# A change to a kernel

A Trainium2 kernel in raw Bass. Each change is traced through the code before it is run; then its result is given, and at the end why.

## The inputs

The reference program's inputs, by name, type and shape:

~~~text
x: float32 [384, 1024]
src: int32 [6528]
dst: int32 [6528]
edge_type_5: int32 [6528]
L0_gnn_edge_type_weights: float32 [4]
L0_gnn_wq: float32 [1024, 1024]
L0_gnn_bq: float32 [1024]
L0_gnn_wk: float32 [1024, 1024]
L0_gnn_bk: float32 [1024]
L0_gnn_wv: float32 [1024, 1024]
L0_gnn_bv: float32 [1024]
L0_gnn_wiq: float32 [1024, 1024]
L0_gnn_biq: float32 [1024]
L0_gnn_wik: float32 [1024, 1024]
L0_gnn_bik: float32 [1024]
L0_gnn_wiv: float32 [1024, 1024]
L0_gnn_biv: float32 [1024]
L0_gnn_wo: float32 [1024, 1024]
L0_gnn_bo: float32 [1024]
~~~

## The kernel

This version passes the check below. Parts that the changes do not touch are left out, as marked.

~~~python
from contextlib import ExitStack
import numpy as np
import concourse.bass as bass
from concourse import mybir
F32 = mybir.dt.float32
F32R = mybir.dt.float32r
F16 = mybir.dt.float16
BF16 = mybir.dt.bfloat16
I32 = mybir.dt.int32
ALU = mybir.AluOpType
ACT = mybir.ActivationFunctionType
P = 128
N = 384
F = 1024
H = 16
D = F // H
NT = N // P
KT = F // P
PAIRS = H // 2
E = 6528
ET = E // P
EG = 4
GROUPS = -(-ET // EG)
DST_ROW = 64
NW = 3 + 3 + 1
SLABS = NW * KT
HALF = 512
LAST_SPLIT = 5
QUARTER = 256
GS = F // HALF
KS = KT // GS
RAW = 3
RING = 4
AHEAD = RING - 1
EPS = 1e-5
LOW = -3.0e38
SCALE = 1.0 / float(np.sqrt(D))
UNWRITTEN = -1.0
assert SCALE == 0.125 and H * D == F and ET * P == E
V0, VV0, Q0, QK0, O0 = 0, KT, 2 * KT, 4 * KT, 6 * KT
BQ, BK, BV, BIQ, BIK, BIV = (n * KT for n in range(6))
WARM = [18, 3, 0]
UNITS_FROM = 2
STEPS = 3 * KT
FIRST_STEPS = 20
ROW_BLOCKS = N // D
CHAIN = (NT + ET) // 2
LATE = CHAIN - NT
UNIT_ORDER = [6, 0, 7, 1, 8, 2, 9, 3, 10, 4, 11, 5, 12]
assert 2 * CHAIN == NT + ET and LATE == 6 * EG and sorted(UNIT_ORDER) == list(range(GROUPS))
LO_ALL = QK0 + 2 + AHEAD
SLABS_OF_STEP = [((37 + 2 * j,), (38 + 2 * j,)) for j in range(PAIRS - 1)]
LAST_SLABS = [51, 52, 53, 54, 55]
assert [s for step in SLABS_OF_STEP for part in step for s in part] + LAST_SLABS == list(range(LO_ALL, SLABS))
def tiles_of(group):
    return range(group * EG, min((group + 1) * EG, ET))
def gat_kernel(nc, slabs, x, edge_cols, edge_rows, edge_weights, biases, bo, out):
    with ExitStack() as ctx:
        def sb(name, shape, dt):
            return ctx.enter_context(nc.sbuf_tensor(name, shape, dt))
        def sem(name):
            return ctx.enter_context(nc.semaphore(name))
# ... lines 63 to 70 left out
        raw = sb("raw", [P, RAW, F], F32)
        w_hi = sb("w_hi", [P, RING, F], F32R)
# ... lines 73 to 82 left out
        bias = sb("bias", [P, 6 * KT], F32)
# ... lines 84 to 102 left out
        stats = sb("stats", [P, NT, 2, 6], F32)
        mean_var = sb("mean_var", [P, NT, 2], F32)
        minus_half = sb("minus_half", [P, NT], F32)
        rstd = sb("rstd", [P, NT], F32)
        shift = sb("shift", [P, NT], F32)
        neg_max = sb("neg_max", [P, 2, 2 * NT], F32)
        row_sum = sb("row_sum", [P, 2, 2 * NT], F32)
# ... lines 110 to 115 left out
        def prob_part(c):
            return prob_flat[:, c * NT * N:(c + 1) * NT * N].rearrange("p (t n) -> p t n", n=N)
# ... lines 118 to 124 left out
        cells = [nc.dram_tensor(f"cells{c}", (N * N + P, 1), F32) for c in range(2)]
        key_rows = nc.dram_tensor("key_rows", (1, E), F32)
        def key_copy(pos):
            (flat, first), n = [
                (prob_flat, 27), (prob_flat, 31), (spare, 0), (work, 0), (work, 4), (work, 8), (prob_flat, 19),
                (prob_flat, 23), (prob_flat, 3), (prob_flat, 7), (prob_flat, 11), (prob_flat, 15), (prob_flat, 0)
            ][pos], len(tiles_of(UNIT_ORDER[pos])) * P
            return flat[:, first * P:first * P + n]
        def cell_rows(c):
            return cells[c][0:N * N, :].rearrange("(t p n) a -> p t (n a)", p=P, n=N)
        banks = ctx.enter_context(nc.psum_tensor("banks", [P, 8, HALF], F32))
        bank = [banks[:, i, :] for i in range(8)]
        h_bank = bank[0:6] + bank[7:8]
        tile_bank = bank[6:8]
        v2_bank = [bank[3:6], bank[0:3]]
        cut = HALF + HALF // 2
        out_pieces = [(0, n, slice(0, HALF), bank[b][:, :]) for n, b in enumerate((4, 5, 2))]
        out_pieces += [(1, n, slice(HALF, F), bank[b][:, :]) for n, b in enumerate((3, 0))]
        out_pieces += [(1, 2, slice(HALF, cut), bank[1][:, 0:cut - HALF]), (1, 2, slice(cut, F), bank[6][:, 0:F - cut])]
        out_rest = bank[1][:, cut - HALF:HALF]
        edges_in, rows_in, small_in, y_in = sem("edges_in"), sem("rows_in"), sem("small_in"), sem("y_in")
        ew_in = sem("ew_in")
        x_in = [[sem(f"x_in{t}_{b}") for b in range(2)] for t in range(NT)]
        slab_in = [sem(f"slab_in{r}") for r in range(RAW)]
        const_step, iota_ok, above_ok = sem("const_step"), sem("iota_ok"), sem("above_ok")
        dump_ok, ident_ok, fill_ok = sem("dump_ok"), sem("ident_ok"), sem("fill_ok")
# ... lines 151 to 155 left out
        scattered = [sem(f"scattered{c}") for c in range(2)]
        mask_in = sem("mask_in")
        sp_step, sp_in, sp_exp, sp_ln, sp_ok = sem("sp_step"), sem("sp_in"), sem("sp_exp"), sem("sp_ln"), sem("sp_ok")
        mask_step, mask_ok = sem("mask_step"), sem("mask_ok")
        stats_step, stats_agg, eps_ok, rstd_ok, shift_ok, h_ok = (
            sem("stats_step"), sem("stats_agg"), sem("eps_ok"), sem("rstd_ok"), sem("shift_ok"), sem("h_ok"))
        h_step, h_last_ok = sem("h_step"), sem("h_last_ok")
        h_turned, h_hi, h_lo = sem("h_turned"), sem("h_hi"), sem("h_lo")
        half_hi, half_lo, early_hi, second_lo = sem("half_hi"), sem("half_lo"), sem("early_hi"), sem("second_lo")
        second_hi = sem("second_hi")
        slab_hi, slab_lo, slab_lo_dve, slab_used = sem("slab_hi"), sem("slab_lo"), sem("slab_lo_dve"), sem("slab_used")
        tile_hi, tile_lo, bias_ok = sem("tile_hi"), sem("tile_lo"), sem("bias_ok")
        v2_done, v2_hi, v2_lo = sem("v2_done"), sem("v2_hi"), sem("v2_lo")
        score_done, masked = sem("score_done"), sem("masked")
        exp_done, inv_ok, prob_ok = sem("exp_done"), sem("inv_ok"), sem("prob_ok")
        pt_done, pt_done_high = sem("pt_done"), sem("pt_done_high")
        pt_hi_ok, pt_lo_ok = sem("pt_hi_ok"), sem("pt_lo_ok")
        head_done, half_ok, head_sum, head_hi, head_lo = (
            sem("head_done"), sem("half_ok"), sem("head_sum"), sem("head_hi"), sem("head_lo"))
        y_ok, out_done, out_ok, stored = sem("y_ok"), sem("out_done"), sem("out_ok"), sem("stored")
        rest_ok = sem("rest_ok")
        halves_done = sem("halves_done")
        def h_turned_at(k, t):
            return h_bank[k][:, t * P:(t + 1) * P] if k < KT - 1 else bank[t][:, N:N + P]
        def h_all(k):
            return h_bank[k][:, 0:N] if k < KT - 1 else banks[:, 0:NT, N:N + P]
        def as_turned(a, k):
            return a[:, k, :] if k < KT - 1 else a[:, k, :].rearrange("p (t m) -> p t m", m=P)
        def score_place(n):
            return (0, 2, 0)[n]
        def head_bank(pair):
            return bank[6:8] if pair < PAIRS - 1 else bank[0:2]
        def turn_place(pair, m):
            return (6, 2, 0)[m] if pair < PAIRS - 2 else (2, 0, 2)[m]
        def in_blocks(a):
            return a.rearrange("p (b d) -> p b d", d=D)
        def prob_chunk(j, n, x):
            return prob[:, j % 2, n, :, x, :]
        def turned(pair, m):
            at = turn_place(pair, m)
            return banks[:, at:at + 2, 0:2 * NT * D].rearrange("p x (n d) -> p n x d", d=D)
        def as_turned_probs(pt, m):
            return pt[:, 2 * m:2 * m + 2, :].rearrange("p b (n x d) -> p (b n) x d", x=2, d=D)
        block = ctx.enter_context(nc.Block())
        def tile_place(t):
            if t < KT:
                return b_hi[:, t, :], b_lo[:, t, :], bias[:, BV + t:BV + t + 1], tile_bank[t % 2]
            if t < 3 * KT:
                j = t - KT
                hi, lo = (b_hi, b_lo) if j < KT else (c_hi, c_lo)
                return hi[:, j % KT, :], lo[:, j % KT, :], bias_qk[:, j // 2, j % 2:j % 2 + 1], tile_bank[t % 2]
            pair, x = (t - 3 * KT) // 2, t % 2
            hi, lo, b = [(q2_hi, q2_lo, BIQ), (k2_hi, k2_lo, BIK)][x]
            return hi[:, :], lo[:, :], bias[:, b + pair:b + pair + 1], bank[pair_place(pair) + x]
        def pair_place(pair):
            return 6 if pair == 1 else 4
        def slabs_done(t):
            return t + 1 if t < KT else t + KT + 1 if t < 3 * KT else QK0 + 2 * ((t - 3 * KT) // 2 + 1)
        def slab_loads(s):
            if Q0 <= s < QK0:
                return [(raw[:, s % RAW, :], slabs[Q0 + (s - Q0) // 2 + KT * (s % 2)])]
            if QK0 <= s < O0:
                first, half = s - s % 2, slice(s % 2 * D, (s % 2 + 1) * D)
                return [(raw[rows_of(x)[0], s % RAW, :], slabs[first + x, half, :]) for x in range(2)]
            return [(raw[:, s % RAW, :], slabs[s])]
        def loads_through(s):
            return sum(len(slab_loads(r)) for r in range(s % RAW, s + 1, RAW))
        def raw_place(s):
            if Q0 <= s < QK0:
                return raw[:, s % RAW, :].rearrange("p (k a d) -> p a k d", a=2, d=D)
            return raw[:, s % RAW, :]
        def split_place(s):
            j = s - O0 - KS
            if Q0 <= s < QK0:
                first = (s - s % 2) % RING
                return tuple(a[:, first:first + 2, :].rearrange("p a (k x d) -> p a k x d", x=2, d=D)[:, :, :, s % 2, :]
                             for a in (w_hi, w_lo))
            if j < 0:
                return w_hi[:, s % RING, :], w_lo[:, s % RING, :]
            hi, lo = (b_hi, b_lo) if j < 3 else (c_hi, c_lo)
            part = slice(j % 3 * F, (j % 3 + 1) * F)
            return tuple(a[:, :, :].rearrange("p k n -> p (k n)")[:, part] for a in (hi, lo))
        def used_place(s):
            return (w_hi[:, s % RING, :], w_lo[:, s % RING, :]) if Q0 <= s < QK0 else split_place(s)
        def last_of(s):
            return s + 1 - s % 2 if Q0 <= s < QK0 else s
        def wait_split_place(eng, s):
            if s >= O0 + KS:
                eng.wait_ge(slab_used, O0)
            elif s >= RING:
                eng.wait_ge(slab_used, last_of(s) - RING + 1)
        def lo_by_vector(s):
            return 2 <= s < LO_ALL
        def lo_count(s):
            return sum(lo_by_vector(r) == lo_by_vector(s) for r in range(s + 1))
        def wait_lo(eng, s):
            eng.wait_ge(slab_lo_dve if lo_by_vector(s) else slab_lo, lo_count(s))
        def pairs_of(g):
            return slice(g * PAIRS // GS, (g + 1) * PAIRS // GS)
        def v2_from(g, t, half, x):
            part, _ = rows_of(half)
            return v2_bank[g][t][part, :].rearrange("p (a b d) -> p a b d", b=2, d=D)[:, :, x, :]
        def chunk_at(j, n, x):
            return 6 * j + 2 * n + x
        def turn_at(pair, m):
            return NT * pair + m
        def x_loads(t, queue):
            if t < NT - 1:
                return [(queue, slice(queue * HALF, (queue + 1) * HALF))]
            return [(b, slice(queue * HALF + b * QUARTER, queue * HALF + (b + 1) * QUARTER)) for b in range(2)]
        def x_part(t, b):
            if t < NT - 1:
                return x_sb[:, t, b * HALF:(b + 1) * HALF]
            return x_sb[:, t, :].rearrange("p (a b c) -> p a b c", a=2, b=2)[:, :, b, :]
        def rows_of(h):
            own = (h % 2) * D
            return slice(own, own + D), slice(D - own, 2 * D - own)
        @block.sync
        def _(sp_eng):
# ... lines 275 to 277 left out
            def load_keys(pos):
                unit = UNIT_ORDER[pos]
                part = key_rows[0:1, unit * EG * P:(unit * EG + len(tiles_of(unit))) * P]
                sp_eng.dma_start(key_copy(pos), part.to_broadcast([P, len(tiles_of(unit)) * P])).then_inc(
                    keys_in[pos], 16)
            for s in range(SLABS):
# ... lines 284 to 289 left out
                for into, source in slab_loads(s):
                    sp_eng.dma_start(into, source).then_inc(slab_in[s % RAW], 16)
                if s == 1:
                    sp_eng.dma_start(ew[:], edge_weights.rearrange("(a n) -> a n", a=1).to_broadcast([P, 4])).then_inc(
                        ew_in, 16)
                    sp_eng.dma_start(bias[:], biases).then_inc(small_in, 16)
                    for i in range(2):
                        sp_eng.dma_start(rows_i[:, i, :], edge_rows[i * DST_ROW:i * DST_ROW + ET, :]).then_inc(rows_in, 16)
# ... lines 298 to 324 left out
            sp_eng.wait_ge(stored, 16 * len(out_pieces))
        @block.gpsimd
        def _(pool):
            nc.gpsimd.iota(iota, pattern=[[1, N]], base=0, channel_multiplier=0,
                           allow_small_or_imprecise_dtypes=True).then_inc(iota_ok, 1)
            nc.gpsimd.memset(above[:], 1.0).then_inc(const_step, 1)
            nc.gpsimd.memset(ident[:], 0.0).then_inc(const_step, 1)
            nc.gpsimd.memset(minus_half[:], -0.5).then_inc(const_step, 1)
            nc.gpsimd.iota(dump[:], pattern=[[0, ET]], base=N * N, channel_multiplier=1,
                           allow_small_or_imprecise_dtypes=True).then_inc(dump_ok, 1)
            for t in range(NT):
                nc.gpsimd.iota(self_cell[:, t:t + 1], pattern=[[0, 1]], base=t * P * (N + 1),
                               channel_multiplier=N + 1).then_inc(dump_ok, 1)
            pool.wait_ge(const_step, 3)
            nc.gpsimd.affine_select(out=above[:], in_=above[:], compare_op=ALU.is_gt, fill=0.0,
                                    base=0, pattern=[[1, P]], channel_multiplier=-1).then_inc(above_ok, 1)
            nc.gpsimd.affine_select(out=ident[:], in_=ident[:], compare_op=ALU.not_equal, fill=1.0,
                                    base=0, pattern=[[-1, P]], channel_multiplier=1).then_inc(ident_ok, 1)
            for c in range(2):
                nc.gpsimd.memset(prob_part(c), (LOW, UNWRITTEN)[c]).then_inc(fill_ok, 1)
            for t in range(NT):
                pool.wait_ge(stats_step, 2 * t + 1)
                left_sum = stats[:, t, 0, 2:3]
                nc.gpsimd.tensor_scalar(left_sum, left_sum, EPS * F, 0.0, ALU.add, ALU.add).then_inc(eps_ok, 1)
                pool.wait_ge(stats_agg, t + 1)
                nc.gpsimd.tensor_tensor(rstd[:, t:t + 1], mean_var[:, t, 1:2], minus_half[:, 0:1],
                                        ALU.pow).then_inc(rstd_ok, 1)
            def split_lo(s):
                hi, lo = split_place(s)
                if s == 1:
                    pool.wait_ge(second_hi, 1)
                    nc.gpsimd.tensor_tensor(lo[:, 0:HALF], raw[:, s, 0:HALF], hi[:, 0:HALF].bitcast(F32),
                                            ALU.subtract).then_inc(second_lo, 1)
                    pool.wait_ge(slab_hi, 1)
                    nc.gpsimd.tensor_tensor(lo[:, HALF:F], raw[:, s, HALF:F], hi[:, HALF:F].bitcast(F32),
                                            ALU.subtract).then_inc(slab_lo, 1)
                    return
                pool.wait_ge(slab_hi, s)
                nc.gpsimd.tensor_tensor(lo, raw[:, s % RAW, :], hi.bitcast(F32), ALU.subtract).then_inc(slab_lo, 1)
            def pair_lo_part(pair):
                pool.wait_ge(head_hi, pair + 1)
                nc.gpsimd.tensor_tensor(a_lo[:, pair, :], head_out, a_hi[:, pair, :].bitcast(F32),
                                        ALU.subtract).then_inc(head_lo, 1)
            pool.wait_ge(early_hi, 1)
            nc.gpsimd.tensor_tensor(w_lo[:, 0, HALF:F], raw[:, 0, HALF:F], w_hi[:, 0, HALF:F].bitcast(F32),
                                    ALU.subtract).then_inc(slab_lo, 1)
            def scatter(i, c):
                if i == 0:
                    pool.wait_ge(filled, 32)
                    pool.wait_ge(sp_ok, 1)
                    pool.wait_ge(dump_ok, 1 + NT)
                else:
                    pool.wait_ge(scattered[c], 16 * i)
                if c == 0 and i < NT:
                    nc.gpsimd.indirect_dma_start(
                        out=cells[0][:, :], out_offset=bass.IndirectOffsetOnAxis(ap=self_cell[:, i:i + 1], axis=0),
                        in_=sp[:, 1, 3:4], in_offset=None).then_inc(scattered[0], 16)
                    return
                t = i - NT if c == 0 else LATE + i
                pool.wait_ge(value_ok, 1)
                pool.wait_ge(cell_ok, UNIT_ORDER.index(t // EG) + 1)
                nc.gpsimd.indirect_dma_start(
                    out=cells[c][:, :], out_offset=bass.IndirectOffsetOnAxis(ap=cell[:, t:t + 1], axis=0),
                    in_=value[:, t:t + 1], in_offset=None).then_inc(scattered[c], 16)
            split_lo(1)
            pool.wait_ge(rows_in, 32)
            nc.gpsimd.tensor_copy(rows, rows_i).then_inc(rows_ok, 1)
            pool.wait_ge(rows_ok, 1)
            nc.gpsimd.tensor_scalar(key_row, rows[:, 0, :], float(N), 0.0, ALU.mult, ALU.add).then_inc(rows_ok, 1)
            pool.wait_ge(rows_ok, 2)
            nc.gpsimd.tensor_tensor(key_row, key_row, rows[:, 1, :], ALU.add).then_inc(key_row_ok, 1)
            done = 0
            while done < 2 * CHAIN:
                scatter(done // 2, done % 2)
                done += 1
            for c in range(2):
                pool.wait_ge(scattered[c], 16 * CHAIN)
                pool.dma_start((mask, mask_late)[c], cell_rows(c)).then_inc(mask_in, 16)
            def norm_part(j, n):
                for x in range(2):
                    c = 2 * n + x
                    pool.wait_ge(inv_ok, 3 * j + n + 1)
                    nc.gpsimd.tensor_scalar(prob_chunk(j, n, x), prob_chunk(j, n, x),
                                            row_inv[:, j % 2, c:c + 1], 1.0, ALU.mult, ALU.mult).then_inc(prob_ok, 1)
            for j in range(PAIRS - 1):
                first, second = SLABS_OF_STEP[j]
# ... lines 411 to 415 left out
                    norm_part(j, n)
                for s in second:
                    split_lo(s)
            last = PAIRS - 1
            norm_part(last, 0)
            norm_part(last, 1)
            pair_lo_part(last - 2)
            norm_part(last, 2)
            for s in LAST_SLABS:
                split_lo(s)
        @block.scalar
        def _(act):
            def split_hi(s):
                act.wait_ge(slab_in[s % RAW], 16 * loads_through(s))
                wait_split_place(act, s)
                nc.scalar.activation(split_place(s)[0], raw_place(s), ACT.Copy).then_inc(slab_hi, 1)
            def tile_hi_part(t):
                hi, _, b, psum = tile_place(t)
                act.wait_ge(slab_used, slabs_done(t))
                if t == KT:
                    act.wait_ge(bias_ok, 4)
                nc.scalar.activation(hi, psum[:, 0:N], ACT.Identity, bias=b).then_inc(tile_hi, 1)
            def bias_parts():
                for x, b in enumerate((BQ, BK)):
                    own, _ = rows_of(x)
                    for half in range(2):
                        part, _ = rows_of(half)
                        nc.scalar.activation(bias_qk[own, :, half], bias[part, b:b + KT], ACT.Copy).then_inc(bias_ok, 1)
            def v2_hi_part(g, ts):
                for t in ts:
                    if t < NT - 1:
                        act.wait_ge(v2_done, g * (NT - 1) + t + 1)
                    else:
                        act.wait_ge(slab_used, VV0 + (g + 1) * KS)
                    for half in range(2):
                        for x in range(2):
                            own, _ = rows_of(x)
                            nc.scalar.activation(v2[own, 2 * t + half, pairs_of(g), x, :], v2_from(g, t, half, x),
                                                 ACT.Copy).then_inc(v2_hi, 1)
            def first_slab_hi():
                half = slice(0, HALF)
                act.wait_ge(slab_in[0], 16)
                nc.scalar.activation(w_hi[:, 0, half], raw[:, 0, half], ACT.Copy).then_inc(half_hi, 1)
            def scale_last(part):
                nc.scalar.activation(x_sb[:, NT - 1, part], x_sb[:, NT - 1, part], ACT.Copy,
                                     scale=rstd[:, NT - 1:NT]).then_inc(h_ok, 1)
            for t in range(NT):
                for b, part in x_loads(t, 1):
                    act.dma_start(x_sb[:, t, part], x[t * P:(t + 1) * P, part]).then_inc(x_in[t][b], 16)
            for t in range(NT):
                if t == NT - 1:
                    first_slab_hi()
                if t < NT - 1:
                    act.wait_ge(shift_ok, t + 1)
                    nc.scalar.activation(x_sb[:, t, :], x_sb[:, t, :], ACT.Relu, scale=rstd[:, t:t + 1],
                                         bias=shift[:, t:t + 1]).then_inc(h_ok, 1)
                else:
                    act.wait_ge(h_step, 1)
                    act.wait_ge(rstd_ok, NT)
                    for part in (slice(0, P), slice(P, HALF)):
                        scale_last(part)
            for k in range(KT):
                if k == KT - 1:
                    act.wait_ge(h_lo, NT)
                act.wait_ge(h_turned, 1 if k == 0 else min(k + 1 + KT // 2, KT))
                nc.scalar.activation(as_turned(a_hi, k), h_all(k), ACT.Copy).then_inc(h_hi, 1)
                if k == KT - 3:
                    act.wait_ge(slab_in[1], 16)
                    nc.scalar.activation(w_hi[:, 1, 0:HALF], raw[:, 1, 0:HALF], ACT.Copy).then_inc(second_hi, 1)
            nc.scalar.activation(w_hi[:, 1, HALF:F], raw[:, 1, HALF:F], ACT.Copy).then_inc(slab_hi, 1)
            for s in range(2, AHEAD):
                split_hi(s)
            act.wait_ge(sp_in, 1)
            nc.scalar.activation(sp[:, 2, :], sp[:, 1, :], ACT.Exp).then_inc(sp_exp, 1)
            act.wait_ge(small_in, 16)
            for s in range(QK0 + 2):
                if s < 2:
                    tile_hi_part(s)
                if Q0 <= s < QK0 and s % 2 == 1:
                    tile_hi_part(s - KT)
                split_hi(s + AHEAD)
                if s < VV0:
                    if s >= 2:
                        tile_hi_part(s)
                    if s == 0:
                        act.wait_ge(sp_exp, 1)
                        nc.scalar.activation(sp[:, 3, :], sp[:, 2, :], ACT.Ln, bias=1.0).then_inc(sp_ln, 1)
                    if s == 2:
                        act.wait_ge(sp_ln, 1)
                        nc.scalar.activation(sp[:, 2, 0:3], minus_half[:], ACT.Exp).then_inc(sp_exp, 1)
                elif s < Q0:
# ... lines 507 to 518 left out
            def pair_hi_part(pair):
                act.wait_ge(head_sum, 2 * pair + 2)
                nc.scalar.activation(a_hi[:, pair, :], head_out, ACT.Copy).then_inc(head_hi, 1)
            def exp_part(j, n):
                for x in range(2):
                    c = 2 * n + x
                    act.wait_ge(masked, chunk_at(j, n, x) + 1)
                    nc.scalar.activation(prob_chunk(j, n, x), prob_chunk(j, n, x), ACT.Exp, scale=-1.0,
                                         bias=neg_max[:, j % 2, c:c + 1],
                                         accum_out=row_sum[:, j % 2, c:c + 1]).then_inc(exp_done, 1)
            def pt_hi_part(pair, m):
                both = pair * ROW_BLOCKS + 2 * m + 2
                act.wait_ge(pt_done, both)
                act.wait_ge(pt_done_high, both)
                if pair >= 1:
                    act.wait_ge(head_done, pair)
                nc.scalar.activation(as_turned_probs(pt_hi, m), turned(pair, m), ACT.Copy).then_inc(pt_hi_ok, 1)
            def half_part(pair):
                act.wait_ge(head_done, pair + 1)
                b = BIV + pair
                for x in range(2):
                    own, other = rows_of(x)
                    nc.scalar.activation(half_sum[own, :], head_bank(pair)[x][other, 0:N], ACT.Identity,
                                         bias=bias[own, b:b + 1]).then_inc(half_ok, 1)
            for j in range(PAIRS - 1):
                first, second = SLABS_OF_STEP[j]
# ... lines 545 to 576 left out
            pair_hi_part(last)
            split_hi(LAST_SLABS[4])
        @block.vector
        def _(dve):
            def edge_keys():
                dve.wait_ge(edges_in, 16)
                nc.vector.tensor_copy(cols[:], cols_i[:, 0:2, :]).then_inc(edge_step, 1)
                nc.vector.tensor_scalar(type3[:], cols_i[:, 2, :], 3, None, ALU.add).then_inc(edge_step, 1)
                dve.wait_ge(edge_step, 2)
                nc.vector.scalar_tensor_tensor(key[:], cols[:, 0, :], float(N), cols[:, 1, :],
                                               op0=ALU.mult, op1=ALU.add).then_inc(edge_step, 1)
                nc.vector.tensor_scalar(cls_e[:], type3[:], 3, None, ALU.bitwise_and).then_inc(edge_step, 1)
                dve.wait_ge(dump_ok, 1)
                dve.wait_ge(edge_step, 4)
                nc.vector.tensor_tensor(key_dump[:], key[:], dump[:], ALU.subtract).then_inc(edge_step, 1)
            def edge_sign():
                dve.wait_ge(ew_in, 16)
                nc.vector.tensor_scalar(sp[:, 0, :], ew[:], -1.0, None, ALU.mult).then_inc(sp_step, 1)
                nc.vector.tensor_scalar(sp[:, 4, :], ew[:], 0.0, None, ALU.max).then_inc(sp_step, 1)
                dve.wait_ge(sp_step, 1)
                nc.vector.tensor_tensor(sp[:, 1, :], sp[:, 0, :], ew[:], ALU.min).then_inc(sp_in, 1)
            def shift_part(t):
                dve.wait_ge(rstd_ok, t + 1)
                nc.vector.scalar_tensor_tensor(shift[:, t:t + 1], mean_var[:, t, 0:1], -1.0, rstd[:, t:t + 1],
                                               op0=ALU.mult, op1=ALU.mult).then_inc(shift_ok, 1)
            def edge_unit_later(pos):
                tiles = tiles_of(UNIT_ORDER[pos])
                dve.wait_ge(keys_in[pos], 16)
                dve.wait_ge(above_ok, 1)
                for i, t in enumerate(tiles):
                    turn = pos * EG + i
                    if turn >= 2:
                        dve.wait_ge(later_ok, turn - 1)
                    nc.vector.scalar_tensor_tensor(
                        junk[:, turn % 2, :], key_copy(pos)[:, i * P:(i + 1) * P], key[:, t:t + 1], above[:],
                        op0=ALU.is_equal, op1=ALU.mult, accum_out=later[:, t:t + 1]).then_inc(later_ok, 1)
            def edge_unit_cells(pos):
                tiles = tiles_of(UNIT_ORDER[pos])
                a, b = tiles[0], tiles[-1] + 1
                dve.wait_ge(later_ok, min(pos * EG + EG, ET))
                nc.vector.scalar_tensor_tensor(live[:, a:b], later[:, a:b], 0.0, key_dump[:, a:b],
                                               op0=ALU.is_equal, op1=ALU.mult).then_inc(live_ok, 1)
                dve.wait_ge(live_ok, pos + 1)
                nc.vector.tensor_tensor(cell[:, a:b], live[:, a:b], dump[:, a:b], ALU.add).then_inc(cell_ok, 1)
            def edge_unit(pos):
                edge_unit_later(pos)
                edge_unit_cells(pos)
            def edge_values():
                dve.wait_ge(sp_ln, 1)
                dve.wait_ge(sp_step, 2)
                nc.vector.tensor_tensor(sp[:, 0, :], sp[:, 3, :], sp[:, 4, :], ALU.add).then_inc(sp_step, 1)
                dve.wait_ge(sp_step, 3)
                nc.vector.tensor_scalar(sp[:, 1, :], sp[:, 0, :], 1.0 / SCALE, None, ALU.mult).then_inc(sp_ok, 1)
                dve.wait_ge(sp_ok, 1)
                nc.vector.tensor_scalar(value_part[:, 0, :], cls_e[:], 0.0, sp[:, 1, 0:1], ALU.is_equal,
                                        ALU.mult).then_inc(value_step, 1)
                for c in range(1, 4):
                    last, into = value_part[:, (c - 1) % 2, :], value if c == 3 else value_part[:, c % 2, :]
                    dve.wait_ge(value_step, 2 * c - 1)
                    nc.vector.tensor_scalar(live[:], cls_e[:], float(c), sp[:, 1, c:c + 1], ALU.is_equal,
                                            ALU.mult).then_inc(value_step, 1)
                    dve.wait_ge(value_step, 2 * c)
                    nc.vector.tensor_tensor(into[:, :], live[:], last, ALU.add).then_inc(
                        value_step if c < 3 else value_ok, 1)
                dve.wait_ge(value_ok, 1)
            for t in range(NT):
                for b in range(2):
                    dve.wait_ge(x_in[t][b], 16 if t < NT - 1 else 32)
                    nc.vector.bn_stats(stats[:, t, b, :], x_part(t, b)).then_inc(stats_step, 1)
                    if t >= 1 and b == 0:
                        shift_part(t - 1)
                dve.wait_ge(stats_step, 2 * (t + 1))
                dve.wait_ge(eps_ok, t + 1)
                nc.vector.bn_aggr(mean_var[:, t, :], stats[:, t, :, :]).then_inc(stats_agg, 1)
            dve.wait_ge(stats_agg, NT)
            for b in range(2):
                h_last = x_sb[:, NT - 1, b * HALF:(b + 1) * HALF]
                nc.vector.tensor_scalar(h_last, h_last, mean_var[:, NT - 1, 0:1], 0.0, ALU.subtract,
                                        ALU.max).then_inc(h_step, 1)
            dve.wait_ge(rstd_ok, NT)
            dve.wait_ge(h_step, 2)
            nc.vector.tensor_scalar(h_last, h_last, rstd[:, NT - 1:NT], None, ALU.mult).then_inc(h_last_ok, 1)
            dve.wait_ge(half_hi, 1)
            nc.vector.tensor_tensor(w_lo[:, 0, 0:HALF], raw[:, 0, 0:HALF], w_hi[:, 0, 0:HALF].bitcast(F32),
                                    ALU.subtract).then_inc(half_lo, 1)
            dve.wait_ge(slab_in[0], 16)
            nc.vector.tensor_copy(w_hi[:, 0, HALF:F], raw[:, 0, HALF:F]).then_inc(early_hi, 1)
            def tile_lo_part(t):
                hi, lo, b, psum = tile_place(t)
                dve.wait_ge(tile_hi, t + 1)
                nc.vector.scalar_tensor_tensor(lo, psum[:, 0:N], b, hi.bitcast(F32),
                                               op0=ALU.add, op1=ALU.subtract).then_inc(tile_lo, 1)
            def v2_lo_part(g, ts):
                for t in ts:
                    dve.wait_ge(v2_hi, 4 * (g * NT + t + 1))
                    for half in range(2):
                        for x in range(2):
                            own, _ = rows_of(x)
                            nc.vector.tensor_tensor(v2[own, 2 * t + half, pairs_of(g), 1 - x, :], v2_from(g, t, half, x),
                                                    v2[own, 2 * t + half, pairs_of(g), x, :].bitcast(F32),
                                                    ALU.subtract).then_inc(v2_lo, 1)
            def pair_lo_part(pair):
                dve.wait_ge(head_hi, pair + 1)
                nc.vector.tensor_tensor(a_lo[:, pair, :], head_out, a_hi[:, pair, :].bitcast(F32),
                                        ALU.subtract).then_inc(head_lo, 1)
            def split_lo(s):
                dve.wait_ge(slab_hi, s)
                hi, lo = split_place(s)
                nc.vector.tensor_tensor(lo, raw_place(s), hi.bitcast(F32), ALU.subtract).then_inc(slab_lo_dve, 1)
            def build_mask():
                dve.wait_ge(mask_in, 32)
                nc.vector.scalar_tensor_tensor(mask_part, mask_late, 0.0, mask, op0=ALU.is_lt,
                                               op1=ALU.mult).then_inc(mask_step, 1)
                dve.wait_ge(mask_step, 1)
                nc.vector.scalar_tensor_tensor(mask, mask_late, 0.0, mask_part, op0=ALU.max,
                                               op1=ALU.add).then_inc(mask_ok, 1)
            for k in range(KT):
                dve.wait_ge(h_hi, k + 1)
                nc.vector.tensor_tensor(as_turned(a_lo, k), h_all(k), as_turned(a_hi, k).bitcast(F32),
                                        ALU.subtract).then_inc(h_lo, 1)
            edge_sign()
            for s in range(2, AHEAD):
                split_lo(s)
            for s in range(QK0 + 2):
                if s < 2:
                    tile_lo_part(s)
                if Q0 <= s < QK0 and s % 2 == 1:
                    tile_lo_part(s - KT)
                if lo_by_vector(s + AHEAD):
# ... lines 706 to 729 left out
            def max_part(j, n):
                for x in range(2):
                    c, at = 2 * n + x, chunk_at(j, n, x)
                    dve.wait_ge(score_done, at + 1)
                    if at == 0:
                        dve.wait_ge(mask_ok, 1)
                    if at == 6:
                        dve.wait_ge(y_ok, NT)
                    nc.vector.tensor_tensor_reduce(
                        out=prob_chunk(j, n, x), in0=in_blocks(bank[score_place(n) + x][:, 0:N]),
                        in1=in_blocks(mask[:, n, :]), scale=-SCALE, scalar=3.4e38, op0=ALU.add, op1=ALU.min,
                        accum_out=neg_max[:, j % 2, c:c + 1]).then_inc(masked, 1)
            def inv_part(j, n):
                dve.wait_ge(exp_done, chunk_at(j, n, 1) + 1)
                nc.vector.reciprocal(row_inv[:, j % 2, 2 * n:2 * n + 2],
                                     row_sum[:, j % 2, 2 * n:2 * n + 2]).then_inc(inv_ok, 1)
            def pt_lo_part(pair, m):
                dve.wait_ge(pt_hi_ok, turn_at(pair, m) + 1)
                nc.vector.tensor_tensor(as_turned_probs(pt_lo, m), turned(pair, m),
                                        as_turned_probs(pt_hi, m).bitcast(F32), ALU.subtract).then_inc(pt_lo_ok, 1)
            def head_part(pair):
                for x in range(2):
                    own, _ = rows_of(x)
                    dve.wait_ge(half_ok, 2 * pair + x + 1)
                    if x == 0 and pair >= 1:
                        dve.wait_ge(head_lo, pair)
                    nc.vector.tensor_tensor(head_out[own, :], head_bank(pair)[x][own, 0:N], half_sum[own, :],
                                            ALU.add).then_inc(head_sum, 1)
            def y_part(t):
                dve.wait_ge(y_in, 16 * (NT + 1))
                nc.vector.tensor_tensor(y[:, t, :], y[:, t, :], bo_sb, ALU.add).then_inc(y_ok, 1)
            for j in range(PAIRS - 1):
                max_part(j, 0)
# ... lines 763 to 799 left out
            for i, (_, n, cols_out, psum) in enumerate(out_pieces):
                dve.wait_ge(out_done, i + 1)
                if i == len(out_pieces) - 1:
                    dve.wait_ge(rest_ok, 1)
                nc.vector.tensor_tensor(y[:, n, cols_out], psum, y[:, n, cols_out], ALU.add).then_inc(out_ok, 1)
                if i == len(out_pieces) - 2:
                    nc.vector.tensor_tensor(y[:, n, cut:F], out_rest, y[:, n, cut:F], ALU.add).then_inc(rest_ok, 1)
        @block.tensor
        def _(pe):
            def products(psum, w, a, first, last):
                nc.tensor.matmul(psum, w[0], a[0], start=first, stop=False)
                nc.tensor.matmul(psum, w[1], a[0], start=False, stop=False)
                return nc.tensor.matmul(psum, w[0], a[1], start=False, stop=last)
            def split_slab(s):
                wait_lo(pe, last_of(s))
                return used_place(s)
# ... lines 816 to 845 left out
            def warm(n):
                for _ in range(n):
                    nc.tensor.matmul(tile_bank[0][:, 0:N], above[:], iota[:], start=True, stop=True)
            def turn_h(k, t):
                mm = nc.tensor.transpose(h_turned_at(k, t), x_sb[:, t, k * P:(k + 1) * P], ident[:])
                if t == NT - 1:
                    mm.then_inc(h_turned, 1)
# ... lines 853 to 869 left out
            def first_tile():
                hi, lo = split_place(0)
                psum = tile_place(0)[3]
                def low_part(k):
                    pe.wait_ge(h_lo, k + 1)
                    return nc.tensor.matmul(psum[:, 0:N], hi[:, k * P:(k + 1) * P], a_lo[:, k, :], start=False,
                                            stop=(k == KT - 1))
                pe.wait_ge(half_hi, 1)
                for k in range(KT):
                    c = slice(k * P, (k + 1) * P)
                    pe.wait_ge(h_hi, k + 1)
                    if k == KT // 2:
                        wait_lo(pe, 0)
                    nc.tensor.matmul(psum[:, 0:N], hi[:, c], a_hi[:, k, :], start=(k == 0), stop=False)
                    if k == 0:
                        pe.wait_ge(half_lo, 1)
                    nc.tensor.matmul(psum[:, 0:N], lo[:, c], a_hi[:, k, :], start=False, stop=False)
                    if k >= 2:
                        low_part(k - 2)
# ... lines 889 to 900 left out
            def pair_steps(pair, first, end):
                if first == 0:
                    pe.wait_ge(v2_lo, 4 * GS * NT)
                    if pair >= 1:
                        pe.wait_ge(tile_lo, 3 * KT + (0, 0, 2, 6)[pair] if pair < 4 else 3 * KT + 2 * pair)
                for step in range(first, end):
                    half, k, p = step // STEPS, step % STEPS // 3, step % 3
                    s, block_at = QK0 + 2 * pair + half, 2 * k + half
                    if step == first or step % STEPS == 0:
                        hi, lo = split_slab(s)
                    if pair == 0 and p == 0:
                        pe.wait_ge(tile_lo, KT + block_at + 1)
                    a_h, a_l = (b_hi, b_lo) if block_at < KT else (c_hi, c_lo)
                    w, a = ((hi, a_h), (lo, a_h), (hi, a_l))[p]
                    for x in range(2):
                        own, _ = rows_of(x)
                        mm = nc.tensor.matmul(bank[pair_place(pair) + x][:, 0:N], w[own, k * P:(k + 1) * P],
                                              a[own, block_at % KT, :], start=(step == 0), stop=(step == 2 * STEPS - 1))
                    if step % STEPS == STEPS - 1:
                        mm.then_inc(slab_used, 1)
            def scores(j, n):
                m, at = slice(n * P, (n + 1) * P), score_place(n)
                if n == 0:
                    pe.wait_ge(tile_lo, 3 * KT + 2 * (j + 1))
                if n == 2:
                    pe.wait_ge(masked, chunk_at(j, 0, 1) + 1)
                elif j >= 2:
                    pe.wait_ge(pt_lo_ok, turn_at(j - 2, (2, 1)[n]) + 1)
                elif j == 1:
                    pe.wait_ge(masked, chunk_at(0, (2, 1)[n], 1) + 1)
                for p, (q, k) in enumerate(((q2_hi, k2_hi), (q2_hi, k2_lo), (q2_lo, k2_hi))):
                    for x in range(2):
                        own, _ = rows_of(x)
                        mm = nc.tensor.matmul(bank[at + x][:, 0:N], q[own, m], k[own, :],
                                              start=(p == 0), stop=(p == 2))
                        if p == 2:
                            mm.then_inc(score_done, 1)
            def turn(pair, m):
                at, j = turn_place(pair, m), pair + 1
                if m == 0:
                    pe.wait_ge(prob_ok, chunk_at(pair, NT - 1, 1) + 1)
                if pair < PAIRS - 2:
                    if m > 0:
                        pe.wait_ge(masked, chunk_at(j, m, 1) + 1)
                    elif pair == 0:
# ... lines 946 to 954 left out
                for b in (2 * m, 2 * m + 1):
                    for n in range(NT):
                        for high in range(2):
                            own = slice(high * D, (high + 1) * D)
                            to = (b % 2 * NT + n) * D
                            columns = prob[own, pair % 2, n, b, :, :].rearrange("p x d -> p (x d)")
# ... lines 961 to 979 left out
            def out_part(piece, ks):
                g, n, cols_out, psum = out_pieces[piece]
                m = slice(n * P, (n + 1) * P)
                for k in ks:
                    s, b = O0 + g * KS + k // GS, k % GS
                    pe.wait_ge(head_lo, k + 1)
                    hi, lo = split_slab(s)
                    start = b * HALF - g * HALF
                    c = slice(cols_out.start + start, cols_out.stop + start)
                    mm = products(psum, (a_hi[:, k, m], a_lo[:, k, m]), (hi[:, c], lo[:, c]),
                                  k == 0, k == KT - 1)
                if k == KT - 1:
                    mm.then_inc(out_done, 1)
            def out_last():
                _, n, _, psum = out_pieces[-2]
                m = slice(n * P, (n + 1) * P)
                parts = [(k, bank[1][:, :], 0, F - HALF, k == 0, False) for k in range(LAST_SPLIT)]
                parts += [(k, psum, 0, cut - HALF, False, k == KT - 1) for k in range(LAST_SPLIT, KT)]
                parts += [(k, out_pieces[-1][3], cut - HALF, F - HALF, k == LAST_SPLIT, k == KT - 1)
                          for k in range(LAST_SPLIT, KT)]
# ... lines 1000 to 1071 left out
def kernel(x, src, dst, edge_type_5, L0_gnn_edge_type_weights, L0_gnn_wq, L0_gnn_bq, L0_gnn_wk, L0_gnn_bk,
# ... lines 1073 to 1076 left out
    def stay(w):
        return np.asarray(w).reshape(KT, P, KT, P).transpose(0, 3, 2, 1).reshape(KT, P, F)
    def move(w):
        return np.asarray(w).reshape(GS, HALF, KS, GS, P).transpose(0, 2, 4, 3, 1).reshape(KT, P, F)
# ... lines 1081 to 1095 left out
    args = [nc.dram_tensor(name, a.shape, mybir.dt.from_np(a.dtype), kind="ExternalInput").ap()
            for name, a in arrays.items()]
    out = nc.dram_tensor("out_y", (N, F), F32, kind="ExternalOutput").ap()
# ... lines 1099 to 1101 left out
~~~

## The check

Each version is built for the chip and then run in the instruction-level simulator with its race detector on. The run must end, and the outputs must be finite and agree with the reference within bounds. A version can fail by a data race, a semaphore race, a deadlock, NaN or inf, wrong values, a read of memory that it has not written, or a refusal by the build. The simulator fills memory that was never written with NaN and refuses most reads of bytes that still belong to an earlier tile. The race detector takes semaphore waits and drains, with what follows from them, as order. Queue order serves between TensorE's matmuls and transposes, except in the row-tile case below; on another engine it does not order a compute instruction's write after an earlier compute instruction's read, whatever the distance. It also counts as data races, when nothing orders them, two engines on one PSUM bank and 32-partition quadrant, reads included; two matmuls from different row tiles of one tiling mode into one bank and quadrant; and two Pool instructions in which different Q7 cores both read or both write the same 16 partitions, the cores being counted from each operand's start partition. A wait on an engine's compute instruction covers its earlier compute instructions. Most reads of SBUF or PSUM bytes last written under another tensor's name are refused, padding included.

## Change 1, to the kernel above

~~~diff
--- before.py
+++ after.py
@@ -174,6 +174,7 @@
             sem("head_done"), sem("half_ok"), sem("head_sum"), sem("head_hi"), sem("head_lo"))
         y_ok, out_done, out_ok, stored = sem("y_ok"), sem("out_done"), sem("out_ok"), sem("stored")
         rest_ok = sem("rest_ok")
+        early_q_hi, early_q_lo = sem("early_q_hi"), sem("early_q_lo")
         halves_done = sem("halves_done")
         def h_turned_at(k, t):
             return h_bank[k][:, t * P:(t + 1) * P] if k < KT - 1 else bank[t][:, N:N + P]
@@ -434,7 +435,11 @@
                 act.wait_ge(slab_used, slabs_done(t))
                 if t == KT:
                     act.wait_ge(bias_ok, 4)
-                nc.scalar.activation(hi, psum[:, 0:N], ACT.Identity, bias=b).then_inc(tile_hi, 1)
+                rest = slice(0, N)
+                if t >= 3 * KT and t % 2 == 0:
+                    rest = slice(P, N)
+                    nc.scalar.activation(hi[:, 0:P], psum[:, 0:P], ACT.Identity, bias=b).then_inc(early_q_hi, 1)
+                nc.scalar.activation(hi[:, rest], psum[:, rest], ACT.Identity, bias=b).then_inc(tile_hi, 1)
             def bias_parts():
                 for x, b in enumerate((BQ, BK)):
                     own, _ = rows_of(x)
@@ -663,8 +668,14 @@
             nc.vector.tensor_copy(w_hi[:, 0, HALF:F], raw[:, 0, HALF:F]).then_inc(early_hi, 1)
             def tile_lo_part(t):
                 hi, lo, b, psum = tile_place(t)
+                rest = slice(0, N)
+                if t >= 3 * KT and t % 2 == 0:
+                    rest = slice(P, N)
+                    dve.wait_ge(early_q_hi, (t - 3 * KT) // 2 + 1)
+                    nc.vector.scalar_tensor_tensor(lo[:, 0:P], psum[:, 0:P], b, hi[:, 0:P].bitcast(F32),
+                                                   op0=ALU.add, op1=ALU.subtract).then_inc(early_q_lo, 1)
                 dve.wait_ge(tile_hi, t + 1)
-                nc.vector.scalar_tensor_tensor(lo, psum[:, 0:N], b, hi.bitcast(F32),
+                nc.vector.scalar_tensor_tensor(lo[:, rest], psum[:, rest], b, hi[:, rest].bitcast(F32),
                                                op0=ALU.add, op1=ALU.subtract).then_inc(tile_lo, 1)
             def v2_lo_part(g, ts):
                 for t in ts:
@@ -921,6 +932,7 @@
             def scores(j, n):
                 m, at = slice(n * P, (n + 1) * P), score_place(n)
                 if n == 0:
+                    pe.wait_ge(early_q_lo, j + 1)
                     pe.wait_ge(tile_lo, 3 * KT + 2 * (j + 1))
                 if n == 2:
                     pe.wait_ge(masked, chunk_at(j, 0, 1) + 1)
~~~

### Trace

1. The diff, hunk by hunk.
- Hunk 1 creates two semaphores, `early_q_hi` and `early_q_lo`.
- Hunk 2 (ScalarE, `tile_hi_part`): for `t >= 3 * KT` and even `t`, the one ACTIVATE over columns 0:384 becomes two. Columns 0:128 increment `early_q_hi`; columns 128:384 increment `tile_hi`.
- Hunk 3 (VectorE, `tile_lo_part`): for the same tiles the subtract becomes two. Columns 0:128 follow `early_q_hi` and increment `early_q_lo`; columns 128:384 follow `tile_hi` and increment `tile_lo`.
- Hunk 4 (TensorE, `scores`): for `n == 0` a wait `early_q_lo >= j + 1` precedes the existing `tile_lo` wait.

2. Which tiles change. KT = 1024/128 = 8, so 3 * KT = 24. Even tiles 24, 26, ..., 38 are x = 0 of pairs 0 to 7. From `tile_place`, x = 0 gives `q2_hi`, `q2_lo`, bias column BIQ + pair, and `bank[pair_place(pair) + x]`. `pair_place` is 6 for pair 1 and 4 otherwise. So tile 24 uses bank 4, tile 26 uses bank 6, and tile 28 and the later ones use bank 4 again. Odd tiles (`k2`) keep `rest = slice(0, N)`, which is the old instruction.

3. Operand legality. `hi[:, 0:P]` and `hi[:, rest]` slice a two-dimensional view along the free dimension, with 128 and 256 columns. The PSUM slices `psum[:, 0:P]` and `psum[:, P:N]` start at bytes 0 and 512 of one 2 KiB bank and are fp32. The bias is a `[P, 1]` column as before, and the VectorE form still has one PSUM tensor input, one SBUF tensor and a pointer scalar. All start at partition 0. Nothing new for the build to refuse is visible here, and no SBUF is added.

4. Semaphore counts. Does `early_q_hi` reach what VectorE asks? Tile 24 asks (24 - 24) // 2 + 1 = 1, tile 30 asks 4, tile 38 asks 8; ScalarE gives one per even tile in ascending pairs. `early_q_lo` likewise reaches 1 at pair 0, 4 at pair 3 and 8 at pair 7, and `scores(j, 0)` asks j + 1. `tile_hi` and `tile_lo` still gain exactly one per tile, so `tile_hi >= t + 1` and `tile_lo >= 3 * KT + 2 * (j + 1)` keep their numbers. Each new semaphore has a single incrementing engine.

5. Could the new waits deadlock? ScalarE's two ACTIVATEs sit behind the same `slab_used >= slabs_done(t)` and need nothing from VectorE between them. VectorE's early part needs only ScalarE's first half. TensorE's added wait is implied by the `tile_lo` wait straight after it, because the early subtract precedes the `tile_lo` increment on VectorE. No cycle arises from these edges.

6. Are the new SBUF reads covered? The early subtract reads `hi[:, 0:P]`, written by the ACTIVATE that increments `early_q_hi`; the wait on value 1 for tile 24 orders it. The late subtract reads `hi[:, P:N]` behind `tile_hi >= 25`. Both halves of `q2_lo` are written before `scores(0, 0)` passes `tile_lo >= 26`. Columns 0:128 and 128:384 partition the 384 columns exactly, so no byte is left unwritten and the arithmetic is unchanged.

7. Is the write of `q2_hi[:, 0:P]` earlier than before with respect to readers in `scores`? It stands at the point where the whole write stood, after the same waits, so its ordering against TensorE is that of the old instruction. The call sites for tiles 24 and up lie in left-out lines, and nothing in the diff moves them.

8. The remaining question is PSUM bank sharing. On ScalarE for tile 24 the sequence is:
`nc.scalar.activation(hi[:, 0:P], psum[:, 0:P], ACT.Identity, bias=b).then_inc(early_q_hi, 1)`
then
`nc.scalar.activation(hi[:, rest], psum[:, rest], ACT.Identity, bias=b).then_inc(tile_hi, 1)`.
The second reads bank 4, columns 128:384, all 128 partitions, hence all four quadrants. On VectorE, `dve.wait_ge(early_q_hi, 1)` is followed by the subtract that reads `psum[:, 0:P]`: bank 4, columns 0:128, the same four quadrants.

9. Does anything order those two reads? VectorE's wait covers only ScalarE's first ACTIVATE and those before it. The wait that would cover the second, `dve.wait_ge(tile_hi, t + 1)`, comes after the early subtract. In the other direction ScalarE's second ACTIVATE has no wait between it and the first, so it does not follow the subtract. When `early_q_hi` fires, the second ACTIVATE is next on ScalarE, so both engines are released onto bank 4 together.

10. Do disjoint columns make this safe? No. The Trainium skill's PSUM page states that two engines on one bank and quadrant at once collide, ScalarE read with VectorE read included, even at disjoint columns; colliding reads mostly return wrong data. The check also counts such pairs, reads included, as data races. Splitting by columns leaves one bank per tile, and both parts span all partitions, so no quadrant separates them.

11. Did the former form avoid this? Formerly VectorE's only read of bank 4 for tile 24 came after `tile_hi >= 25`, which followed ScalarE's only read of it. The same care shows in `v2_lo_part`, whose wait `v2_hi >= 4 * (g * NT + t + 1)` covers all four ScalarE reads of a bank, and in `head_part`, where the early x = 0 read overlaps ScalarE only on the other bank of the pair. The change drops that separation for q tiles alone.

12. Repetition. The pattern recurs for tile 26 on bank 6 and for tiles 28 to 38 on bank 4. The late subtract itself, behind `tile_hi`, is ordered after both ACTIVATEs and does not conflict with them.

13. Weighing. Counts, shapes, legality and initialisation close, and no deadlock is seen. The unordered pair of step 9 exists on every schedule, first at tile 24, since no printed semaphore relates the two reads. A left-out line could order them only if it made VectorE wait for the second ACTIVATE somewhere ahead of the early subtract, or stood between the two ACTIVATEs; both functions are printed whole and hold no such line. The forecast is a data race reported as a PSUM bank conflict between ScalarE and VectorE on bank 4.

Verdict before the run: it fails with a data race (chance of passing: 4 in 100).

### Result

The version failed with a data race.

~~~text
PsumBankConflict: PSUM bank conflict (core 0): DVE READ(banks) and the earlier Activation READ(banks) both use PSUM bank 4, partitions 0-31, and nothing orders them: the earlier instruction is Activation instruction #111 and engine DVE is only synchronized with Activation instructions through #110.
Prior Instruction I-974 : ACT Activation out=[dt.float32r@q2_hi_set+128:[[384, 128], [1, 256]]] in=[dt.float32@banks_set+2176:[[4096, 128], [1, 256]], dt.float32@bias_set+24:[[48, 128], [1, 1]], 1, 0] func=ActivationFunctionType.Identity  update:S[tile_hi]++1
Current Instruction I-1716 : DVE TensorScalarPtr wait:S[early_q_hi]>=1 out=[dt.float32r@q2_lo_set:[[384, 128], [1, 128]]] in=[dt.float32@banks_set+2048:[[4096, 128], [1, 128]], dt.float32@bias_set+24:[[48, 128], [1, 1]], dt.float32@q2_hi_set:[[384, 128], [1, 128]]] op0=AluOpType.add reverse0=False op1=AluOpType.subtract reverse1=False apply_transpose=False is_tensor_scalar_addr=False is_scalar_tensor_tensor=True is_tensor_tensor_scan=False negate_second_output=False  update:S[early_q_lo]++1
~~~

## Why change 1 failed

Another version passed the same check. Against the failing version (the hunks that bear on the fault; 5 others are left out):

~~~diff
--- before.py
+++ after.py
@@ -174,7 +174,6 @@
             sem("head_done"), sem("half_ok"), sem("head_sum"), sem("head_hi"), sem("head_lo"))
         y_ok, out_done, out_ok, stored = sem("y_ok"), sem("out_done"), sem("out_ok"), sem("stored")
         rest_ok = sem("rest_ok")
-        early_q_hi, early_q_lo = sem("early_q_hi"), sem("early_q_lo")
         halves_done = sem("halves_done")
         def h_turned_at(k, t):
             return h_bank[k][:, t * P:(t + 1) * P] if k < KT - 1 else bank[t][:, N:N + P]
@@ -435,11 +438,7 @@
                 act.wait_ge(slab_used, slabs_done(t))
                 if t == KT:
                     act.wait_ge(bias_ok, 4)
-                rest = slice(0, N)
-                if t >= 3 * KT and t % 2 == 0:
-                    rest = slice(P, N)
-                    nc.scalar.activation(hi[:, 0:P], psum[:, 0:P], ACT.Identity, bias=b).then_inc(early_q_hi, 1)
-                nc.scalar.activation(hi[:, rest], psum[:, rest], ACT.Identity, bias=b).then_inc(tile_hi, 1)
+                nc.scalar.activation(hi, psum[:, 0:N], ACT.Identity, bias=b).then_inc(tile_hi, 1)
             def bias_parts():
                 for x, b in enumerate((BQ, BK)):
                     own, _ = rows_of(x)
@@ -661,21 +648,16 @@
             dve.wait_ge(rstd_ok, NT)
             dve.wait_ge(h_step, 2)
             nc.vector.tensor_scalar(h_last, h_last, rstd[:, NT - 1:NT], None, ALU.mult).then_inc(h_last_ok, 1)
+            dve.wait_ge(slab_in[0], 16)
+            nc.vector.tensor_copy(w_hi[:, 0, 0:HALF], raw[:, 0, 0:HALF]).then_inc(half_hi, 1)
             dve.wait_ge(half_hi, 1)
             nc.vector.tensor_tensor(w_lo[:, 0, 0:HALF], raw[:, 0, 0:HALF], w_hi[:, 0, 0:HALF].bitcast(F32),
                                     ALU.subtract).then_inc(half_lo, 1)
-            dve.wait_ge(slab_in[0], 16)
             nc.vector.tensor_copy(w_hi[:, 0, HALF:F], raw[:, 0, HALF:F]).then_inc(early_hi, 1)
             def tile_lo_part(t):
                 hi, lo, b, psum = tile_place(t)
-                rest = slice(0, N)
-                if t >= 3 * KT and t % 2 == 0:
-                    rest = slice(P, N)
-                    dve.wait_ge(early_q_hi, (t - 3 * KT) // 2 + 1)
-                    nc.vector.scalar_tensor_tensor(lo[:, 0:P], psum[:, 0:P], b, hi[:, 0:P].bitcast(F32),
-                                                   op0=ALU.add, op1=ALU.subtract).then_inc(early_q_lo, 1)
                 dve.wait_ge(tile_hi, t + 1)
-                nc.vector.scalar_tensor_tensor(lo[:, rest], psum[:, rest], b, hi[:, rest].bitcast(F32),
+                nc.vector.scalar_tensor_tensor(lo, psum[:, 0:N], b, hi.bitcast(F32),
                                                op0=ALU.add, op1=ALU.subtract).then_inc(tile_lo, 1)
             def v2_lo_part(g, ts):
                 for t in ts:
@@ -932,7 +914,6 @@
             def scores(j, n):
                 m, at = slice(n * P, (n + 1) * P), score_place(n)
                 if n == 0:
-                    pe.wait_ge(early_q_lo, j + 1)
                     pe.wait_ge(tile_lo, 3 * KT + 2 * (j + 1))
                 if n == 2:
                     pe.wait_ge(masked, chunk_at(j, 0, 1) + 1)
~~~

For tile 24 the changed `tile_hi_part` reads bank 4 twice on ScalarE. The first ACTIVATE covers columns 0:128 and increments `early_q_hi`; the second covers 128:384 and increments `tile_hi`. VectorE waits `early_q_hi` >= 1, then reads `psum[:, 0:P]` of the same bank.

The message names this pair. I-974 reads `banks_set+2176`, which is 4 * 512 + 128. I-1716 reads `banks_set+2048`, the start of bank 4. VectorE is synchronized with Activation instructions only through #110, and I-974 is #111. The `tile_hi` wait that would cover #111 stands after the early subtract, and nothing holds #111 back for VectorE.

The deciding rule is in the message: one PSUM bank, partitions 0-31, two engines, no order. Disjoint columns do not help.

The repair returns both functions to one instruction over `psum[:, 0:N]`, with VectorE's only read behind `tile_hi` >= t + 1. It also removes the two semaphores and the wait in `scores`. This cures the race, since that wait follows ScalarE's only read of that tile in its bank, as in the first kernel.

A chip would be harmed if the reads overlap: the Trainium skill's PSUM page reports that ScalarE and VectorE reads of one bank and quadrant, at disjoint columns too, raise `PSUM_COLLISION` and mostly return wrong data. A chip run of this version: not run.

The trace in hindsight. Steps 8 and 9 decided it: the wait on `early_q_hi` covers only the first ACTIVATE, while the second reads the same bank. The message confirms this with #110 against #111.

The recount agrees: tile 24 is pair 0, bank 4, bias column 24; tile 26 uses bank 6; tiles 28 to 38 use bank 4; `tile_lo` must reach 24 + 2 = 26 for `scores(0, 0)`. 

Step 7 rested partly on left-out call sites, as it said. The result settles the doubt in step 13 over an ordering line out of sight: there is none for this pair. The recurrence at the later even tiles is likely, not run. No second fault was named.

To carry over. When an ACTIVATE that evacuates a PSUM bank is split by columns so that VectorE can start on the first part, check that VectorE's wait also covers ScalarE's remaining reads of that bank and quadrant, or that those remaining reads wait for VectorE's read; separate columns, and reads on both sides, do not make it safe.
